# Prologue pipeline unrolled in Python; the shift path's PSUM and SBUF buffers split into two partition halves; the residual scaling of y moved behind the prologue

A Trainium2 kernel in raw Bass, reviewed for correctness before it was run.

## The reference

~~~python
import numpy as np
import jax
import jax.numpy as jnp
def _softmax(x, axis=-1):
    return jax.nn.softmax(x, axis=axis)
def _gelu(x):
    return jax.nn.gelu(x, approximate=True)
def _silu(x):
    return jax.nn.silu(x)
def _sigmoid(x):
    return jax.nn.sigmoid(x)
def _layernorm(x, axis=-1, eps=1e-05):
    m = jnp.mean(x, axis=axis, keepdims=True)
    v = jnp.var(x, axis=axis, keepdims=True)
    return (x - m) / jnp.sqrt(v + eps)
def _scatter_add(tgt, idx, src, axis=0):
    return tgt.at[idx].add(src)
def _segment_sum(src, seg, n):
    return jax.ops.segment_sum(src, seg, n)
kernel_name = 'mk_prb_d1_jaxref_r8_9a9192'
def setup_inputs(seed: int=0):
    np.random.seed(seed)
    _w = jnp.asarray
    def _L0_attn_setup():
        import jax, jax.numpy as jnp
        import numpy as np
        import math
        HID_DIM = 128
        NUM_HEADS = 8
        QK_DIM = HID_DIM // 8
        key = jax.random.key(seed)
        ks = jax.random.split(key, 7)
        B, M, C = (4, 256, HID_DIM)
        gain = math.sqrt(2.0)
        def xavier(k, fan_in, fan_out):
            std = gain * math.sqrt(2.0 / (fan_in + fan_out))
            a = math.sqrt(3.0) * std
            return jax.random.uniform(k, (fan_out, fan_in), jnp.float32, -a, a)
        x = jax.random.normal(ks[0], (B, M, C), jnp.float32)
        Wq = xavier(ks[1], C, QK_DIM)
        Wk = xavier(ks[2], C, QK_DIM)
        Wv = xavier(ks[3], C, C)
        bq = jnp.zeros((QK_DIM,), jnp.float32)
        bk = jnp.zeros((QK_DIM,), jnp.float32)
        bv = jnp.zeros((C,), jnp.float32)
        gamma = jnp.zeros((1,), jnp.float32)
        return {'x': x, 'Wq': Wq, 'bq': bq, 'Wk': Wk, 'bk': bk, 'Wv': Wv, 'bv': bv, 'gamma': gamma}
    _L0_attn_in = _L0_attn_setup()
    def _L0_ffn_setup():
        import math
        import jax, jax.numpy as jnp
        import numpy as np
        B, S, H = (4, 512, 128)
        FFN = 512
        E = 16
        N_ZERO, N_COPY, N_CONST = (1, 1, 2)
        MLP_START = N_ZERO + N_COPY + N_CONST
        E_MLP = E - MLP_START
        TOP_K = 2
        CAP_FACTOR = 1.0
        EPS = 1e-05
        def _rmsnorm(x, w, eps):
            return x * jax.lax.rsqrt(jnp.mean(x * x, axis=-1, keepdims=True) + eps) * w
        key = jax.random.key(seed)
        ks = jax.random.split(key, 6)
        std = jnp.float32(0.02)
        return {'x': jax.random.normal(ks[0], (B, S, H), jnp.float32), 'norm_weight': jnp.ones((H,), jnp.float32), 'router_weight': jax.random.normal(ks[1], (E, H), jnp.float32) * std, 'router_bias': jnp.zeros((E,), jnp.float32), 'fc1_weight': jax.random.normal(ks[2], (E_MLP, FFN, H), jnp.float32) * std, 'fc1_bias': jnp.zeros((E_MLP, FFN), jnp.float32), 'fc2_weight': jax.random.normal(ks[3], (E_MLP, H, FFN), jnp.float32) * std, 'fc2_bias': jnp.zeros((E_MLP, H), jnp.float32), 'constant_vectors': jax.random.normal(ks[4], (N_CONST, H), jnp.float32) * std}
    _L0_ffn_in = _L0_ffn_setup()
    _d = {'L0_attn_x': _L0_attn_in['x'], 'L0_attn_Wq': _L0_attn_in['Wq'], 'L0_attn_bq': _L0_attn_in['bq'], 'L0_attn_Wk': _L0_attn_in['Wk'], 'L0_attn_bk': _L0_attn_in['bk'], 'L0_attn_Wv': _L0_attn_in['Wv'], 'L0_attn_bv': _L0_attn_in['bv'], 'L0_attn_gamma': _L0_attn_in['gamma'], 'L0_ffn_norm_weight': _L0_ffn_in['norm_weight'], 'L0_ffn_router_weight': _L0_ffn_in['router_weight'], 'L0_ffn_router_bias': _L0_ffn_in['router_bias'], 'L0_ffn_fc1_weight': _L0_ffn_in['fc1_weight'], 'L0_ffn_fc1_bias': _L0_ffn_in['fc1_bias'], 'L0_ffn_fc2_weight': _L0_ffn_in['fc2_weight'], 'L0_ffn_fc2_bias': _L0_ffn_in['fc2_bias'], 'L0_ffn_constant_vectors': _L0_ffn_in['constant_vectors']}
    _x0 = _d['L0_attn_x']
    _d['L0_attn_x'] = jax.random.normal(jax.random.fold_in(jax.random.key(seed), 1), (8, 1024, 128), dtype=_x0.dtype)
    del _x0
    return _d
def reference(L0_attn_x, L0_attn_Wq, L0_attn_bq, L0_attn_Wk, L0_attn_bk, L0_attn_Wv, L0_attn_bv, L0_attn_gamma, L0_ffn_norm_weight, L0_ffn_router_weight, L0_ffn_router_bias, L0_ffn_fc1_weight, L0_ffn_fc1_bias, L0_ffn_fc2_weight, L0_ffn_fc2_bias, L0_ffn_constant_vectors):
    def _L0_attn_ref(x, Wq, bq, Wk, bk, Wv, bv, gamma):
        import jax, jax.numpy as jnp
        import numpy as np
        import math
        HID_DIM = 128
        NUM_HEADS = 8
        QK_DIM = HID_DIM // 8
        B, M, C = x.shape
        H = NUM_HEADS
        dqk = QK_DIM // H
        dv = C // H
        q = (x @ Wq.T + bq).reshape(B, M, H, dqk)
        k = (x @ Wk.T + bk).reshape(B, M, H, dqk)
        v = (x @ Wv.T + bv).reshape(B, M, H, dv)
        scores = jnp.einsum('bmhd,bnhd->bhmn', q, k) / math.sqrt(dqk)
        scores = jnp.where(scores >= 0, scores, 0.2 * scores)
        beta = jax.nn.softmax(scores, axis=-1)
        out = jnp.einsum('bhmn,bnhd->bmhd', beta, v).reshape(B, M, C)
        return gamma * out + x
    def _L0_ffn_ref(x, norm_weight, router_weight, router_bias, fc1_weight, fc1_bias, fc2_weight, fc2_bias, constant_vectors):
        import math
        import jax, jax.numpy as jnp
        import numpy as np
        B, S, H = (4, 512, 128)
        FFN = 512
        E = 16
        N_ZERO, N_COPY, N_CONST = (1, 1, 2)
        MLP_START = N_ZERO + N_COPY + N_CONST
        E_MLP = E - MLP_START
        TOP_K = 2
        CAP_FACTOR = 1.0
        EPS = 1e-05
        def _rmsnorm(x, w, eps):
            return x * jax.lax.rsqrt(jnp.mean(x * x, axis=-1, keepdims=True) + eps) * w
        Bsz, Sl, Hd = x.shape
        N = Bsz * Sl
        CAP = int(math.ceil(CAP_FACTOR * N * TOP_K / E))
        x_flat = x.reshape(N, Hd)
        xn = _rmsnorm(x_flat, norm_weight, EPS)
        logits = xn @ router_weight.T + router_bias
        probs = jax.nn.softmax(logits, axis=-1)
        gate_vals, expert_idx = jax.lax.top_k(probs, TOP_K)
        e_flat = expert_idx.reshape(-1)
        g_flat = gate_vals.reshape(-1)
        oh = jax.nn.one_hot(e_flat, E, dtype=jnp.int32)
        pos = jnp.sum(jnp.cumsum(oh, axis=0) * oh, axis=-1) - 1
        keep = pos < CAP
        slot = jnp.clip(pos, 0, CAP - 1)
        tok = jnp.repeat(jnp.arange(N), TOP_K)
        contrib = xn[tok] * keep[:, None].astype(x.dtype)
        dispatch = jnp.zeros((E, CAP, Hd), x.dtype).at[e_flat, slot].add(contrib)
        out_zero = jnp.zeros((N_ZERO, CAP, Hd), x.dtype)
        out_copy = dispatch[N_ZERO:N_ZERO + N_COPY]
        out_const = jnp.broadcast_to(constant_vectors[:, None, :], (N_CONST, CAP, Hd))
        dm = dispatch[MLP_START:]
        h = jnp.einsum('ech,efh->ecf', dm, fc1_weight) + fc1_bias[:, None, :]
        h = jax.nn.gelu(h, approximate=False)
        out_mlp = jnp.einsum('ecf,ehf->ech', h, fc2_weight) + fc2_bias[:, None, :]
        expert_out = jnp.concatenate([out_zero, out_copy, out_const, out_mlp], axis=0)
        gathered = expert_out[e_flat, slot]
        w = g_flat * keep.astype(g_flat.dtype)
        combined = (gathered * w[:, None]).reshape(N, TOP_K, Hd).sum(axis=1)
        gate_sums = w.reshape(N, TOP_K).sum(axis=1, keepdims=True)
        out = combined / jnp.where(gate_sums > 0, gate_sums, 1.0)
        return out.reshape(Bsz, Sl, Hd)
    x = L0_attn_x
    xn = _layernorm(x, axis=-1)
    x = x + _L0_attn_ref(xn, L0_attn_Wq, L0_attn_bq, L0_attn_Wk, L0_attn_bk, L0_attn_Wv, L0_attn_bv, L0_attn_gamma) + _L0_ffn_ref(xn, L0_ffn_norm_weight, L0_ffn_router_weight, L0_ffn_router_bias, L0_ffn_fc1_weight, L0_ffn_fc1_bias, L0_ffn_fc2_weight, L0_ffn_fc2_bias, L0_ffn_constant_vectors)
    return x
_drawn_inputs = setup_inputs
def setup_inputs(seed=0):
    import zlib
    import numpy as np
    out = dict(_drawn_inputs(seed))
    spreads = {'L0_attn_bq': (0.0, 0.1),
     'L0_attn_bk': (0.0, 0.1),
     'L0_attn_bv': (0.0, 0.1),
     'L0_ffn_norm_weight': (1.0, 0.2),
     'L0_ffn_router_bias': (0.0, 0.1),
     'L0_ffn_fc1_bias': (0.0, 0.8),
     'L0_ffn_fc2_bias': (0.0, 0.276)}
    factors = {'L0_ffn_fc1_weight': 3.545, 'L0_ffn_fc2_weight': 3.194, 'L0_ffn_constant_vectors': 21.822}
    for name, (base, spread) in spreads.items():
        noise = np.random.default_rng([zlib.crc32(name.encode()), seed]).standard_normal(out[name].shape)
        drawn = base * np.exp(spread * noise) if base else spread * noise
        out[name] = jnp.asarray(drawn.astype(out[name].dtype))
    for name, factor in factors.items():
        out[name] = (out[name] * factor).astype(out[name].dtype)
    return out
~~~

## The kernel before

This version passed the check below.

Parts that the change does not touch are left out, as marked.

~~~python
from contextlib import ExitStack
import concourse.bass as bass
from concourse import mybir
F32 = mybir.dt.float32
BF16 = mybir.dt.bfloat16
I32 = mybir.dt.int32
ALU = mybir.AluOpType
ACT = mybir.ActivationFunctionType
AX = mybir.AxisListType
P = 128
B, M, C = 8, 1024, 128
T = B * M
NT = T // P
TB = M // P
H, DV, DQ = 8, 16, 2
HG = 4
NHG = H // HG
GT = 4
LAGS = 6
GW = GT * P
HALF = 512
QP = H * DQ
KROW = 64
HP = 32
PROWS = KROW + 3 * QP
NPROD = 3 * 3 * DQ
NROW = NPROD + 1
TILE = 64
ONES = TILE - 2
DIRS = 16
E, E_MLP, FFN = 16, 12, 512
FC = FFN // P
CAP = T * 2 // E
SLOTS = E_MLP * CAP
ST = CAP // P
SKIP = float(1 << 20)
BELOW = 1e30
EPS = 1e-5
SLOPE = 0.2
BH = 3
STORES = ((0,), (1,), (2, 3), (4, 5), (6, 7))
NG = T // P // 2
TAKEN = 1
NQ = M // HALF
PAIRS = HG // 2
NPB = NHG * NQ
UP = TB * PAIRS
NUB = NPB * UP
RING = 3
AHEAD = 2
BUFS = 4
GB = 2
EVAC = 4
TURN = 6
DENOM = 12
FINISH = 13
C_ID, C_TRI, C_KDIR, C_PDIR, C_RDIR, C_BO = 0, 128, 256, 384, 512, 640
C_DESC, C_SCALE, NCONST = 672, 688, 689
def constants():
# ... lines 60 to 81 left out
    c[KROW:, C_SCALE] = 1.0 / math.sqrt(DQ)
    return c
def build(nc, x, consts, w_qk, b_qk, w_vr, b_v, r_b, n_w, n_w_row, w1t, b1, w2t, b2, cvec, gamma, out):
    parts_dram = nc.dram_tensor("parts_dram", [2, NROW * H, T], BF16, kind="Internal").ap()
    disp = nc.dram_tensor("disp", [SLOTS, C], F32, kind="Internal").ap()
    eout = nc.dram_tensor("eout", [SLOTS, C], F32, kind="Internal").ap()
    with ExitStack() as ctx:
        def sb(name, shape, dt=F32):
            return ctx.enter_context(nc.sbuf_tensor(name, shape, dt))
        def sem(name):
            return ctx.enter_context(nc.semaphore(name))
# ... lines 93 to 111 left out
        (mean, var, rstd, r2, s4, s5, s6, s7) = (st[:, k, :] for k in range(8))
        y_scale, y_bias = s6, s4
        xs = sb("xs", [P, 2, GT, C])
        parts = sb("parts", [P, 2, 3, GW], BF16)
        hat1 = sb("hat1", [P, GW], BF16)
        hat = sb("hat", [P, 2, GW], BF16)
        kmax2 = sb("kmax2", [P, 2])
        kmax = sb("kmax", [P, 1])
        bok = sb("bok", [P, HP], BF16)
        ub = sb("ub", [2 * HP, GW])
        shift = sb("shift", [2 * HP, GW], BF16)
        kz = sb("kz", [P, NHG, PAIRS, M], BF16)
        q2 = sb("q2", [P, NHG, M], BF16)
        w1 = sb("w1", [P, 4 * FFN])
        vp = sb("vp", [P, NHG, TB, HG, 32])
        pr = sb("pr", [P, BUFS, HG, HALF])
        ot = sb("ot", [P, 2, HALF])
        rg = sb("rg", [P, GT, HG])
        att = sb("att", [P, 2, GT, HG, DV])
        rowones = sb("rowones", [1, M], BF16)
        ef = pr[:].rearrange("p k g m -> p (k g m)").rearrange("p (a m) -> p a m", m=M)
# ... lines 133 to 146 left out
        second = total2
        gate, rank, at, keep, tmp = (small[:, k:k + 2, :] for k in (4, 6, 8, 10, 12))
        rank_b = small[:, 14, :].bitcast(BF16).rearrange("p (k t) -> p k t", k=2)
        hs, dt_, yo = ef[:, 0:4, :], ef[:, 4, :], ef[:, 7, :]
        dd = [xs[:].rearrange("p u t c -> p (u t c)"), ef[:, 5, :]]
        b2s = pflat[:, 0:2 * C].rearrange("p (u c) -> p u c", c=C)
        g1 = xs[:].rearrange("p u (t k) c -> p u t k c", k=2)
        ps = ctx.enter_context(nc.psum_tensor("ps", [P, 8, HALF], F32))
        ps_t, ps_qk, ps_v, ps_p = ps[:, 0, :], ps[:, 1, :], ps[:, 2:4, :], ps[:, 6:8, :]
        ps_ku, ps_u = ps[:, 4, :], ps[0:2 * HP, 5, :]
        ring = [ps[:, 2 * k:2 * k + 2, :] for k in range(RING)]
        acc = [ps[:, 2 * RING + k, :] for k in range(2)]
        ps_acc = ps[:, 6:8, :]
        names = ("x_in0 x_in1 x_in2 x_in3 x_in4 x_in5 x_in6 x_in7 w_in zero_in const_rdy bns stat_d stat_a stat_rdy "
                 "xn_rdy tr_rdy xnt_rdy qk_rdy proj_rdy "
                 "v_rdy y_upd hi_rdy rem_rdy mid_rdy lo_rdy xn2_rdy v_evac lg_rdy parts_out0 parts_out1 dir_rdy ext_rdy "
                 "kmax_rdy bok_rdy hat1_rdy hat_rdy u_rdy ub_rdy shift_rdy shift_out0 shift_out1 "
                 "qz_init weighted gate_rdy row_step route max_rdy off_rdy reset_rdy r_exp cnt_rdy pos_rdy ztile init_rdy kz_init "
                 "ld0 ld1 vp_rdy s1 relu s2 exps pv acc_evac o_rdy rg_rdy att_rdy y_att "
                 "scat staged pool_step carry "
                 "ed0 ed1 etr edt fc1 gel fc2 yo_rdy yo_out gath0 gath1 comb final").split()
        S = {n: sem(n) for n in names}
        block = ctx.enter_context(nc.Block())
        DV1 = DV + 1
        NLOAD = 16 * 3 * HG
        GS = 2 * NT
        def wait_done(engine, name, count):
            if not (isinstance(count, int) and count <= 0):
                engine.wait_ge(S[name], count)
        def groups(engine, step, meanwhile={}):
            def locate(b, u):
                def at(lag):
                    before, v = (lag - u + 1) // 2, (u - lag) % 2
                    if isinstance(b, int) and not 0 <= 2 * b + u - lag < 2 * B:
                        return None
                    return b - before, v, 2 * (b - before) + v
                return at
            for n in range(LAGS):
                step(locate(n // 2, n % 2))
            with engine.Fori(LAGS // 2, B) as b:
                for u in range(2):
                    step(locate(b, u))
            for n in range(LAGS):
                step(locate(B + n // 2, n % 2))
                if n in meanwhile:
                    meanwhile[n]()
        ONE = 1
        FROM_ONE = ("gel", "yo_rdy", "yo_out")
        CO0 = 2
        def unit_of(i):
            p, n = divmod(i, UP)
            return p, p // NQ % NHG, p % NQ, n // PAIRS, n % PAIRS
        def pass_at(b, hg, qh):
            return (b * NHG + hg) * NQ + qh
        @block.sync
        def _(sp):
            for b in range(B):
                sp.dma_start(y[:, bass.ts(b, TB), :],
                             x[bass.ts(b, M), :].rearrange("(t p) c -> p t c", p=P)).then_inc(S[f"x_in{b}"], 16)
            sp.wait_ge(S["init_rdy"], 1)
            sp.wait_ge(S["ztile"], 1)
# ... lines 208 to 215 left out
            def store_parts(at):
                if at(0):
                    b, u, n = at(0)
                    cols = bass.ds(b * M + u * GW, GW)
                    sp.wait_ge(S["lo_rdy"], n + 1)
                    sp.dma_start(parts_dram[0, 0:NPROD * H, cols].rearrange("(i p) t -> p i t", i=3),
                                 parts[0:3 * QP, u, :, :]).then_inc(S[f"parts_out{u}"], 16)
                    for i in range(3):
                        r = i * 3 * QP
                        sp.dma_start(parts_dram[1, r:r + 3 * QP, cols].rearrange("(x p) t -> p x t", x=3),
                                     parts[KROW + i * QP:KROW + (i + 1) * QP, u, :, :]).then_inc(S[f"parts_out{u}"], 16)
                if at(5):
                    b, u, n = at(5)
                    if u == 1:
                        sp.wait_ge(S["shift_rdy"], b + 1)
                        for v in range(2):
                            sp.dma_start(parts_dram[0, NPROD * H:NROW * H, bass.ds(b * M + v * GW, GW)],
                                         shift[HP * v:HP * v + H, :]).then_inc(S[f"shift_out{v}"], 16)
            groups(sp, store_parts)
            for u in range(2):
                sp.wait_ge(S[f"parts_out{u}"], 64 * B)
                sp.wait_ge(S[f"shift_out{u}"], 16 * B)
            sp.wait_ge(S["kz_init"], 16 * NHG * HG)
            def load_operands(b, hg):
                if b > 0:
                    sp.wait_ge(S["s2"], UP * (pass_at(b - 1, hg, NQ - 1) + 1))
                for g in range(HG):
                    h = hg * HG + g
                    tok = bass.ts(b, M)
                    krows = parts_dram[1, :, tok].rearrange("(r h) t -> h r t", h=H)[h]
                    qrows = parts_dram[0, :, tok].rearrange("(r h) t -> h r t", h=H)[h]
# ... lines 247 to 251 left out
            def store_sequence(s):
                sp.wait_ge(S["comb"], CO0 + TB // GB * (s + 1))
                sp.sem_inc(S["carry"], 1)
                sp.wait_ge(S["y_att"], NPB * (s + 1))
                sp.dma_start(out[bass.ts(s, M), :].rearrange("(t p) c -> p t c", p=P),
                             y[:, bass.ts(s, TB), :]).then_inc(S["final"], 16)
            for b in range(BH):
                for hg in range(NHG):
# ... lines 260 to 262 left out
            def load_expert(e, u):
                for dst, src in ((w1[:, (2 * u) * FFN:(2 * u + 1) * FFN], w1t[bass.ds(e, 1), :, :].rearrange("a p f -> p (a f)")),
                                 (w1[:, (2 * u + 1) * FFN:(2 * u + 2) * FFN], w2t[bass.ds(e, 1), :, :].rearrange("a p f -> p (a f)")),
                                 (b1s[:, u, :], b1[bass.ds(e, 1), :, :].rearrange("a p f -> p (a f)")),
                                 (b2s[:, u, :], b2[bass.ds(e, 1), :].partition_broadcast(P)),
                                 (dd[u], disp[bass.ds(e * CAP, CAP), :].rearrange("(p j) c -> p (j c)", p=P))):
                    sp.dma_start(dst, src).then_inc(S[f"ed{u}"], 16)
            def store_expert(e):
# ... lines 271 to 275 left out
            load_expert(1, 1)
            with sp.Fori(0, E_MLP // 2 - 1) as k:
                for u in range(2):
                    store_expert(2 * k + u)
# ... lines 280 to 292 left out
        def _(pool):
# ... lines 294 to 299 left out
            pool.memset(q2[:].rearrange("p a m -> p (a m)").bitcast(F32), 0.0).then_inc(S["qz_init"], 1)
            def prologue(at):
                if at(1):
                    b, u, n = at(1)
                    pool.wait_ge(S["hi_rdy"], n + 1)
                    wait_done(pool, "lo_rdy", n - 1)
                    pool.tensor_tensor(rem[0:PROWS, u, :], v32[0:PROWS, u, :], parts[0:PROWS, u, 0, :],
                                       ALU.subtract).then_inc(S["rem_rdy"], 1)
                if at(1):
                    b, u, n = at(1)
                    pool.wait_ge(S["mid_rdy"], n + 1)
                    pool.tensor_tensor(parts[0:PROWS, u, 2, :], rem[0:PROWS, u, :], parts[0:PROWS, u, 1, :],
                                       ALU.subtract).then_inc(S["lo_rdy"], 1)
            groups(pool, prologue)
            pool.wait_ge(S["zero_in"], 16 * E_MLP)
            restarts = reset.rearrange("p (e t) -> p e t", t=NT)
            pool.memset(restarts[:, :, 1:NT], 1.0)
            pool.memset(restarts[:, :, 0:1], 0.0).then_inc(S["reset_rdy"], 1)
            pool.wait_ge(S["v_evac"], 2 * B)
            pool.wait_ge(S["y_upd"], 2 * B)
            pool.wait_ge(S["xn2_rdy"], 2 * B)
            pool.wait_ge(S["zero_in"], 16 * E_MLP)
            def value_rows(b, hg):
                if b > 0:
                    pool.wait_ge(S["pv"], TB * (pass_at(b - 1, hg, NQ - 1) + 1))
                pool.tensor_copy(vp[:, hg, :, :, 0:DV1],
                                 va[:, bass.ts(b, TB), hg * HG:(hg + 1) * HG, :]).then_inc(S["vp_rdy"], 1)
            def add_attention(p):
                b, hg, qh = p // NPB, p // NQ % NHG, p % NQ
                pool.wait_ge(S["att_rdy"], p + 1)
                ys = y[:, bass.ds(b * TB + qh * GT, GT), hg * HG * DV:(hg + 1) * HG * DV]
                pool.tensor_tensor(ys, ys, att[:, p % 2, :, :, :].rearrange("p t g d -> p t (g d)"),
                                   ALU.add).then_inc(S["y_att"], 1)
            def stage(s, count):
                pool.tensor_copy(idxs[:], idx[:, :, bass.ds(s * TB, TB)]).then_inc(S["staged"], 1)
                pool.wait_ge(S["staged"], count)
                pool.sem_inc(S["carry"], 1)
# ... lines 337 to 339 left out
            def share(p, first, last, total):
                n = last - first - TAKEN
                q = min(p - first, n)
                return range(q * total // n, min(q + 1, n) * total // n)
            def scatter(p):
                mine = share(p, 0, BH * NPB, GS)
                for j, m in enumerate(mine):
                    s, t, k = m // (2 * TB), m // 2 % TB, m % 2
                    if m % (2 * TB) == 0:
                        wait_done(pool, "scat", 16 * m)
                        pool.tensor_copy(xs[:].rearrange("p u t c -> p (u t) c"), xn2[:, bass.ds(s * TB, TB), :])
                        stage(s, s + 1)
                    paced(p, j, len(mine))
                    pool.indirect_dma_start(
                        out=disp, out_offset=bass.IndirectOffsetOnAxis(ap=idxs[:, k, t:t + 1], axis=0),
                        in_=xs[:, t // GT, t % GT, :], in_offset=None,
                        bounds_check=SLOTS - 1, oob_is_err=False).then_inc(S["scat"], 16)
            def fetch(g, p, j, count):
# ... lines 358 to 369 left out
            def combine(g, added):
# ... lines 371 to 380 left out
                for c in range(2):
                    pool.wait_ge(S["weighted"], 2 * g + 1 + c)
                    pool.sem_inc(S["carry"], 1)
                    pool.tensor_tensor(yt, yt, rows[:, :, c, :], ALU.add).then_inc(S["comb" if c else "weighted"], 1)
            def gather(p):
                mine = share(p, BH * NPB, B * NPB, NG)
# ... lines 387 to 406 left out
            def settle(p):
                if p >= BH * NPB:
                    done = share(p + 1, BH * NPB, B * NPB, NG)
                    pool.wait_ge(S["comb"], CO0 + (NG if done.stop == NG else max(done.stop - 1, 0)))
                add_attention(p)
            value_rows(0, 0)
# ... lines 413 to 433 left out
            with pool.Fori(0, B) as b:
# ... lines 435 to 437 left out
                for k in range(3):
                    weight = co[:, 2 + k, tiles].unsqueeze(2).broadcast_to([P, TB, C])
                    what = xb if k == 0 else cv[:, k - 1, :].unsqueeze(1).broadcast_to([P, TB, C])
                    pool.tensor_tensor(xb, what, weight, ALU.mult).then_inc(S["pool_step"], 1)
                    pool.wait_ge(S["pool_step"], 7 * b + 2 * k + 1)
# ... lines 443 to 451 left out
        def _(act):
# ... lines 453 to 463 left out
            def prologue(at):
                if at(3):
                    b, u, n = at(3)
                    act.wait_ge(S["dir_rdy"], n + 1)
                    wait_done(act, "hat_rdy", n)
                    act.activation(hat1[:], ps_p[:, 0, :], ACT.Relu).then_inc(S["hat1_rdy"], 1)
                if at(6):
                    b, u, n = at(6)
                    if u == 1:
                        act.wait_ge(S["u_rdy"], n + 1)
                        wait_done(act, "shift_rdy", b)
                        act.copy(ub[:], ps_u).then_inc(S["ub_rdy"], 1)
                if at(1):
                    b, u, n = at(1)
                    act.wait_ge(S["qk_rdy"], n + 1)
                    wait_done(act, "rem_rdy", n - 1)
                    act.activation(v32[0:PROWS, u, :], ps_qk[0:PROWS, :], ACT.Identity, bias=bqk[0:PROWS, 0:1],
                                   scale=cst[0:PROWS, C_SCALE:C_SCALE + 1]).then_inc(S["v_rdy"], 1)
                    act.wait_ge(S["v_rdy"], n + 1)
                    wait_done(act, f"parts_out{u}", 64 * b)
                    wait_done(act, "dir_rdy", n - 1)
                    act.copy(parts[0:PROWS, u, 0, :], v32[0:PROWS, u, :]).then_inc(S["hi_rdy"], 1)
                    act.wait_ge(S["proj_rdy"], n + 1)
                    for half in range(2):
                        last = act.mul(va[:, bass.ds(b * TB + u * GT + 2 * half, 2), :, 0:DV],
                                       ps_v[:, half, :].rearrange("p (t c) -> p t c", t=2)[:, :, 0:C]
                                       .rearrange("p t (h d) -> p t h d", h=H), gam[:, 0:1])
                    last.then_inc(S["v_evac"], 1)
                if at(0):
                    b, u, n = at(0)
                    act.wait_ge(S["tr_rdy"], n + 1)
                    wait_done(act, "proj_rdy", n - 1)
                    act.copy(xnt[:, u, :], ps_t).then_inc(S["xnt_rdy"], 1)
                    for t in range(GT):
                        tt = bass.ds(b * TB + u * GT + t, 1)
                        yt = y[:, tt, :].rearrange("p a c -> p (a c)")
                        last = act.activation(yt, yt, ACT.Identity, scale=y_scale[:, tt], bias=y_bias[:, tt])
                    last.then_inc(S["y_upd"], 1)
                if at(1):
                    b, u, n = at(1)
                    act.wait_ge(S["rem_rdy"], n + 1)
                    act.copy(parts[0:PROWS, u, 1, :], rem[0:PROWS, u, :]).then_inc(S["mid_rdy"], 1)
            def expert_exponentials():
                act.wait_ge(S["off_rdy"], 1)
                act.activation(gate[:, 1, :], inv, ACT.Exp).then_inc(S["r_exp"], 1)
            groups(act, prologue)
            expert_exponentials()
            act.wait_ge(S["gate_rdy"], 1)
            def evacuate(p):
                act.wait_ge(S["pv"], TB * (p + 1))
                wait_done(act, "o_rdy", p - 1)
                act.copy(ot[:, p % 2, :], acc[p % 2]).then_inc(S["acc_evac"], 1)
            def exponentials(i):
                p, hg, qh, kc, pair = unit_of(i)
                c = i // PAIRS
                act.wait_ge(S["s2"], i + 1)
                if pair == 0:
                    wait_done(act, "pv", c - BUFS + 1)
                act.activation(pr[:, c % BUFS, 2 * pair:2 * pair + 2, :], ring[i % RING], ACT.Exp, scale=SLOPE
                               ).then_inc(S["exps"], 1)
            def attention(b0, b1):
                first, end = b0 * NUB, b1 * NUB
                for i in range(first, end):
                    if i % UP == EVAC and i > first + UP:
                        evacuate(i // UP - 1)
                    if i == (BUFS - 1) * PAIRS:
# ... lines 530 to 535 left out
            def take_turned(e):
                for half in range(2):
                    act.wait_ge(S["etr"], 2 * e + half + 1)
                    act.copy(dt_[:, half * HALF:(half + 1) * HALF], ps[:, half, :]).then_inc(S["edt"], 1)
            def expert(e, u, last):
                for n in range(2 * FC):
                    half, f = n // FC, n % FC
                    act.wait_ge(S["fc1"], 2 * FC * e + n + 1)
                    act.activation(hs[:, f, half * HALF:(half + 1) * HALF], ps[:, 2 + n % 4, :], ACT.Gelu,
                                   bias=b1s[:, u, f:f + 1]).then_inc(S["gel"], 1)
                if not last:
                    take_turned(e + 1)
            take_turned(0)
            with act.Fori(0, E_MLP // 2 - 1) as k:
                for u in range(2):
                    expert(2 * k + u, u, False)
# ... lines 552 to 554 left out
        @block.tensor
        def _(pe):
            pe.wait_ge(S["const_rdy"], 4)
            pe.wait_ge(S["init_rdy"], 1)
            def prologue(at):
                if at(5):
                    b, u, n = at(5)
                    pe.wait_ge(S["hat_rdy"], n + 1)
                    pe.wait_ge(S["bok_rdy"], b + 1)
                    wait_done(pe, "shift_rdy", b)
                    pe.matmul(ps_u[HP * u:HP * u + HP, :], bok[:], hat[:, u, :], start=True, stop=True,
                              tile_position=(0, HP * u)).then_inc(S["u_rdy"], 1)
                if at(1):
                    b, u, n = at(1)
                    pe.wait_ge(S["xnt_rdy"], n + 1)
                    wait_done(pe, "v_rdy", n)
                    pe.matmul(ps_qk[0:PROWS, :], wqk[:], xnt[:, u, :], start=True, stop=True).then_inc(S["qk_rdy"], 1)
                    wait_done(pe, "v_evac", n)
                    wait_done(pe, "lg_rdy", n)
                    for t in range(GT):
                        last = pe.matmul(ps_v[:, t // 2, (t % 2) * 256:(t % 2) * 256 + C + E],
                                         xnt[:, u, t * P:(t + 1) * P], wvr[:], start=True, stop=True)
                    last.then_inc(S["proj_rdy"], 1)
                if at(0):
                    b, u, n = at(0)
                    pe.wait_ge(S["xn_rdy"], n + 1)
                    wait_done(pe, "xnt_rdy", n)
                    for t in range(GT):
                        last = pe.transpose(ps_t[:, t * P:(t + 1) * P], xs[:, u, t, :], ident)
                    last.then_inc(S["tr_rdy"], 1)
                if at(2):
                    b, u, n = at(2)
                    pe.wait_ge(S["hi_rdy"], n + 1)
                    wait_done(pe, "ext_rdy", n)
                    wait_done(pe, "hat_rdy", n)
                    for o, col in ((ps_ku, C_KDIR), (ps_p[:, 0, :], C_PDIR), (ps_p[:, 1, :], C_RDIR)):
                        last = pe.matmul(o, cbf[0:PROWS, col:col + P], parts[0:PROWS, u, 0, :], start=True, stop=True)
                    last.then_inc(S["dir_rdy"], 1)
            groups(pe, prologue)
            for n, (lhs, rhs) in enumerate(((cbf[:, C_TRI:C_TRI + P], cnt), (onesb[:], incl))):
                pe.wait_ge(S["cnt_rdy"], n + 1)
                for half in range(2):
                    last = pe.matmul(ps_acc[:, half, :], lhs, rhs[:, half * HALF:(half + 1) * HALF], start=(n == 0),
                                     stop=(n == 1))
            last.then_inc(S["pos_rdy"], 1)
            def scores(i):
                p, hg, qh, kc, pair = unit_of(i)
                if i % (NQ * UP) == 0:
                    pe.wait_ge(S[f"ld{hg}"], NLOAD * (p // NPB + 1))
                wait_done(pe, "exps", i - RING + 1)
                for k in range(2):
                    r = TILE * k
                    last = pe.matmul(ring[i % RING][:, k, :], kz[r:r + ONES, hg, pair, kc * P:(kc + 1) * P],
                                     q2[r:r + ONES, hg, qh * HALF:(qh + 1) * HALF], start=True, stop=True,
                                     tile_position=(r, 0))
                last.then_inc(S["s1"], 1)
            def shifted(i):
                p, hg, qh, kc, pair = unit_of(i)
                pe.wait_ge(S["relu"], i + 1)
                for k in range(2):
                    r = TILE * k
                    last = pe.matmul(ring[i % RING][:, k, :], kz[r:r + TILE, hg, pair, kc * P:(kc + 1) * P],
                                     q2[r:r + TILE, hg, qh * HALF:(qh + 1) * HALF], start=False, stop=True,
                                     tile_position=(r, 0), skip_group_check=True)
                last.then_inc(S["s2"], 1)
            def values(c, half):
# ... lines 621 to 623 left out
                pe.wait_ge(S["exps"], PAIRS * (c + 1))
                if kc == 0 and half == 0:
                    if p == 0:
                        pe.wait_ge(S["gate_rdy"], 1)
# ... lines 628 to 669 left out
            def expert(e, u, last):
                pe.wait_ge(S["edt"], 2 * (e + 1))
                for n in range(2 * FC):
# ... lines 673 to 676 left out
                    pe.matmul(ps[:, 2 + n % 4, :], w1[:, 2 * u * FFN + f * P:2 * u * FFN + (f + 1) * P],
                              dt_[:, half * HALF:(half + 1) * HALF], start=True, stop=True).then_inc(S["fc1"], 1)
                pe.wait_ge(S["yo_rdy"], ONE + e)
                for half in range(2):
# ... lines 681 to 699 left out
        def _(dve):
            step = [0]
            stat = S["bns"]
            def link(ins):
                step[0] += 1
                ins.then_inc(stat, 1)
                dve.wait_ge(stat, step[0])
            for name in FROM_ONE:
                dve.sem_inc(S[name], ONE)
# ... lines 709 to 718 left out
            dve.tensor_scalar(bqk[0:PROWS, :], bqk[0:PROWS, :], cst[0:PROWS, C_SCALE:C_SCALE + 1], None, ALU.mult
                              ).then_inc(S["const_rdy"], 1)
            dve.tensor_scalar(bvg[:], bvg[:], gam[:, 0:1], None, ALU.mult).then_inc(S["const_rdy"], 1)
            me, se, mo, so = (bst[:, :, k] for k in (1, 2, 4, 5))
            link(dve.tensor_tensor(mean, me, mo, ALU.add))
            link(dve.tensor_tensor(s6, me, mo, ALU.subtract))
            link(dve.tensor_tensor(var, se, so, ALU.add))
            link(dve.tensor_tensor(s6, s6, s6, ALU.mult))
            link(dve.tensor_scalar(mean, mean, 0.5, None, ALU.mult))
            link(dve.tensor_scalar(var, var, 1.0 / C, None, ALU.mult))
            link(dve.scalar_tensor_tensor(out=var, in0=s6, scalar=0.25, in1=var, op0=ALU.mult, op1=ALU.add))
            dve.tensor_scalar(s4, var, EPS, None, ALU.add).then_inc(S["stat_d"], 1)
            dve.wait_ge(S["stat_a"], 1)
            link(dve.reciprocal(rstd, rstd))
            dve.tensor_scalar(y_scale, rstd, 1.0, None, ALU.add).then_inc(S["stat_rdy"], 1)
            dve.scalar_tensor_tensor(out=y_bias, in0=mean, scalar=-1.0, in1=rstd, op0=ALU.mult, op1=ALU.mult
                                     ).then_inc(S["stat_rdy"], 1)
            link(dve.tensor_tensor(s7, var, rstd, ALU.mult))
            link(dve.tensor_tensor(s7, s7, rstd, ALU.mult))
            dve.tensor_scalar(s5, s7, EPS, None, ALU.add).then_inc(S["stat_d"], 1)
            dve.wait_ge(S["stat_a"], 2)
            dve.reciprocal(r2, r2).then_inc(S["stat_rdy"], 1)
            dve.wait_ge(S["stat_rdy"], 3)
            def prologue(at):
                if at(0):
                    b, u, n = at(0)
                    wait_done(dve, "tr_rdy", n - 1)
                    wait_done(dve, "xn2_rdy", n - 1)
                    for t in range(GT):
                        tt = bass.ds(b * TB + u * GT + t, 1)
                        last = dve.tensor_scalar(xs[:, u, t, :], y[:, tt, :].rearrange("p a c -> p (a c)"),
                                                 mean[:, tt], rstd[:, tt], ALU.subtract, ALU.mult)
                    last.then_inc(S["xn_rdy"], 1)
                if at(6):
                    b, u, n = at(6)
                    if u == 1:
                        dve.wait_ge(S["ub_rdy"], b + 1)
                        for v in range(2):
                            wait_done(dve, f"shift_out{v}", 16 * b)
                        dve.scalar_tensor_tensor(out=shift[:], in0=ps_u, scalar=1.0 / SLOPE, in1=ub[:],
                                                 op0=ALU.mult, op1=ALU.max).then_inc(S["shift_rdy"], 1)
                if at(3):
                    b, u, n = at(3)
                    dve.wait_ge(S["dir_rdy"], n + 1)
                    wait_done(dve, "kmax_rdy", b)
                    dve.tensor_reduce(kmax2[:, u:u + 1], ps_ku, AX.X, ALU.max).then_inc(S["ext_rdy"], 1)
                    dve.wait_ge(S["hat1_rdy"], n + 1)
                    wait_done(dve, "u_rdy", n - 1)
                    dve.scalar_tensor_tensor(out=hat[:, u, :], in0=ps_p[:, 1, :], scalar=0.0, in1=hat1[:],
                                             op0=ALU.max, op1=ALU.min).then_inc(S["hat_rdy"], 1)
                    if u == 1:
                        dve.wait_ge(S["ext_rdy"], n + 1)
                        dve.tensor_tensor(kmax[:], kmax2[:, 0:1], kmax2[:, 1:2], ALU.max).then_inc(S["kmax_rdy"], 1)
                        dve.wait_ge(S["kmax_rdy"], b + 1)
                        wait_done(dve, "u_rdy", 2 * b)
                        dve.tensor_scalar(bok[:], cbf[:, C_BO:C_BO + HP], kmax[:, 0:1], None, ALU.mult
                                          ).then_inc(S["bok_rdy"], 1)
                if at(1):
                    b, u, n = at(1)
                    tiles = bass.ds(b * TB + u * GT, GT)
                    dve.wait_ge(S["proj_rdy"], n + 1)
                    dve.wait_ge(S["v_evac"], n + 1)
# ... lines 781 to 784 left out
                if at(0):
                    b, u, n = at(0)
                    dve.wait_ge(S["xn_rdy"], n + 1)
                    for t in range(GT):
                        tt = bass.ds(b * TB + u * GT + t, 1)
                        last = dve.scalar_tensor_tensor(out=xn2[:, tt, :].rearrange("p a c -> p (a c)"),
                                                        in0=xs[:, u, t, :], scalar=r2[:, tt], in1=nwr[:],
                                                        op0=ALU.mult, op1=ALU.mult)
                    last.then_inc(S["xn2_rdy"], 1)
            def tiles_of(v):
                return v.rearrange("p (t e) -> p t e", e=E)
            def per_tile(v):
                return v.unsqueeze(2).broadcast_to([P, NT, E])
            onehot = oh1, oh2
            descb = cbf[:, C_DESC:C_DESC + E].unsqueeze(1).broadcast_to([P, NT, E])
            def first_of_equals(k, value, largest):
# ... lines 801 to 804 left out
                link(dve.tensor_tensor(tiles_of(onehot[k]), tiles_of(rank_of), per_tile(rank_b[:, k, :]), ALU.is_equal))
            def first_choice():
                dve.wait_ge(S["zero_in"], 16 * E_MLP)
                dve.wait_ge(S["lg_rdy"], 2 * B)
                link(dve.tensor_tensor(lg[:], lg[:], rb[:].unsqueeze(1).broadcast_to([P, NT, E]), ALU.add))
                dve.tensor_reduce(top, lg[:], AX.X, ALU.max).then_inc(S["max_rdy"], 1)
                dve.wait_ge(S["max_rdy"], 1)
                first_of_equals(0, lg[:], top)
            def second_value():
                link(dve.scalar_tensor_tensor(out=ex, in0=oh1, scalar=-BELOW, in1=lg[:].rearrange("p t e -> p (t e)"),
                                              op0=ALU.mult, op1=ALU.add))
                link(dve.tensor_reduce(second, tiles_of(ex), AX.X, ALU.max))
                dve.tensor_tensor(inv, second, top, ALU.subtract).then_inc(S["off_rdy"], 1)
            def second_choice():
                first_of_equals(1, tiles_of(ex), second)
            groups(dve, prologue, {0: first_choice, 2: second_value, 3: second_choice})
            dve.tensor_tensor(cnt.rearrange("p (e t) -> p e t", t=NT), oh1.rearrange("p (t e) -> p e t", e=E),
                              oh2.rearrange("p (t e) -> p e t", e=E), ALU.add).then_inc(S["cnt_rdy"], 1)
            dve.memset(gate[:, 0, :], 1.0)
            dve.wait_ge(S["cnt_rdy"], 1)
            dve.wait_ge(S["reset_rdy"], 1)
            dve.tensor_tensor_scan(incl, reset, cnt, 0.0, ALU.mult, ALU.add).then_inc(S["cnt_rdy"], 1)
            dve.wait_ge(S["pos_rdy"], 1)
            pos = ps_acc.rearrange("p a m -> p (a m)").rearrange("p (e t) -> p t e", t=NT)
            for k in range(2):
                dve.tensor_tensor(tiles_of(prod[k]), pos, tiles_of(onehot[k]), ALU.mult).then_inc(stat, 1)
                step[0] += 1
            dve.wait_ge(stat, step[0])
            for k in range(2):
                last = dve.tensor_reduce(at[:, k, :], tiles_of(prod[k]), AX.X, ALU.add)
            link(last)
            link(dve.tensor_scalar(keep, at, float(CAP), None, ALU.is_lt))
            dve.wait_ge(S["r_exp"], 1)
            link(dve.tensor_tensor(gate, gate, keep, ALU.mult))
            link(dve.tensor_tensor(total, gate[:, 0, :], gate[:, 1, :], ALU.add))
            link(dve.tensor_scalar(inv, total, 0.0, None, ALU.is_le))
            link(dve.tensor_tensor(total2, total, inv, ALU.add))
            link(dve.reciprocal(inv, total2))
            dve.tensor_tensor(gate, gate, inv.unsqueeze(1).broadcast_to([P, 2, NT]), ALU.mult).then_inc(S["gate_rdy"], 1)
            def turned(p):
                return acc[p % 2].rearrange("p (t g c) -> p t g c", g=HG, c=32)
            def denominators(p):
                dve.wait_ge(S["o_rdy"], p + 1)
                dve.reciprocal(rg[:], turned(p)[:, :, :, DV]).then_inc(S["rg_rdy"], 1)
            def finish(p):
                dve.wait_ge(S["rg_rdy"], p + 1)
                wait_done(dve, "y_att", p - 1)
                dve.tensor_tensor(att[:, p % 2, :, :, :], turned(p)[:, :, :, 0:DV],
                                  rg[:].unsqueeze(3).broadcast_to([P, GT, HG, DV]), ALU.mult
                                  ).then_inc(S["att_rdy"], 1)
            def attention(b0, b1):
                first, end = b0 * NUB, b1 * NUB
                for i in range(first, end):
# ... lines 858 to 863 left out
                    s = ring[i % RING]
                    dve.tensor_scalar(s, s, 0.0, 1.0 / SLOPE - 1.0, ALU.max, ALU.mult).then_inc(S["relu"], 1)
                denominators(end // UP - 1)
                finish(end // UP - 1)
# ... lines 868 to 878 left out
_INS = ("x", "consts", "w_qk", "b_qk", "w_vr", "b_v", "r_b", "n_w", "n_w_row", "w1t", "b1", "w2t", "b2", "cvec",
        "gamma")
def layouts(i):
# ... lines 882 to 885 left out
    for n, width in (("W", C), ("b", 1)):
        r = np.zeros((PROWS, width), np.float32)
        r[0:3 * QP] = np.tile(q[n], (3, 1))
        r[KROW:] = np.tile(k[n], (3, 1))
# ... lines 890 to 907 left out
def kernel(**inputs):
# ... lines 909 to 914 left out
    for name in _INS:
        v = np.ascontiguousarray(laid[name])
        arrays[f"in_{name}"] = v
        args.append(nc.dram_tensor(f"in_{name}", v.shape, mybir.dt.from_np(v.dtype), kind="ExternalInput").ap())
    out = nc.dram_tensor("out", [T, C], F32, kind="ExternalOutput").ap()
# ... lines 920 to 923 left out
~~~

## The change

The change shortens the prologue's critical path. `groups` becomes a fully unrolled Python loop, so every trip has constant counts and no back edge. `ps_u`, `ub` and `shift` are double-buffered by sequence parity in partitions 0-63 and 64-127, so PE, ACT, DVE and the store may run one sequence further ahead. The in-place scaling of `y` leaves ACT's pipelined steps and runs once per sequence after the prologue, in time that ACT would otherwise spend waiting for the router.

~~~diff
--- before.py
+++ after.py
@@ -117,10 +117,10 @@
         hat = sb("hat", [P, 2, GW], BF16)
         kmax2 = sb("kmax2", [P, 2])
         kmax = sb("kmax", [P, 1])
         bok = sb("bok", [P, HP], BF16)
-        ub = sb("ub", [2 * HP, GW])
-        shift = sb("shift", [2 * HP, GW], BF16)
+        ub = sb("ub", [P, GW])
+        shift = sb("shift", [P, GW], BF16)
         kz = sb("kz", [P, NHG, PAIRS, M], BF16)
         q2 = sb("q2", [P, NHG, M], BF16)
         w1 = sb("w1", [P, 4 * FFN])
         vp = sb("vp", [P, NHG, TB, HG, 32])
@@ -152,9 +152,9 @@
         b2s = pflat[:, 0:2 * C].rearrange("p (u c) -> p u c", c=C)
         g1 = xs[:].rearrange("p u (t k) c -> p u t k c", k=2)
         ps = ctx.enter_context(nc.psum_tensor("ps", [P, 8, HALF], F32))
         ps_t, ps_qk, ps_v, ps_p = ps[:, 0, :], ps[:, 1, :], ps[:, 2:4, :], ps[:, 6:8, :]
-        ps_ku, ps_u = ps[:, 4, :], ps[0:2 * HP, 5, :]
+        ps_ku, ps_u = ps[:, 4, :], ps[:, 5, :]
         ring = [ps[:, 2 * k:2 * k + 2, :] for k in range(RING)]
         acc = [ps[:, 2 * RING + k, :] for k in range(2)]
         ps_acc = ps[:, 6:8, :]
         names = ("x_in0 x_in1 x_in2 x_in3 x_in4 x_in5 x_in6 x_in7 w_in zero_in const_rdy bns stat_d stat_a stat_rdy "
@@ -172,25 +172,20 @@
         GS = 2 * NT
         def wait_done(engine, name, count):
             if not (isinstance(count, int) and count <= 0):
                 engine.wait_ge(S[name], count)
-        def groups(engine, step, meanwhile={}):
-            def locate(b, u):
+        def groups(step, meanwhile={}):
+            def locate(n):
                 def at(lag):
-                    before, v = (lag - u + 1) // 2, (u - lag) % 2
-                    if isinstance(b, int) and not 0 <= 2 * b + u - lag < 2 * B:
-                        return None
-                    return b - before, v, 2 * (b - before) + v
+                    m = n - lag
+                    return (m // 2, m % 2, m) if 0 <= m < 2 * B else None
                 return at
-            for n in range(LAGS):
-                step(locate(n // 2, n % 2))
-            with engine.Fori(LAGS // 2, B) as b:
-                for u in range(2):
-                    step(locate(b, u))
-            for n in range(LAGS):
-                step(locate(B + n // 2, n % 2))
+            for n in range(2 * B + LAGS):
+                step(locate(n))
                 if n in meanwhile:
                     meanwhile[n]()
+        def shift_rows(b):
+            return slice(2 * HP * (b % 2), 2 * HP * (b % 2) + 2 * HP)
         ONE = 1
         FROM_ONE = ("gel", "yo_rdy", "yo_out")
         CO0 = 2
         def unit_of(i):
@@ -229,10 +224,10 @@
                     if u == 1:
                         sp.wait_ge(S["shift_rdy"], b + 1)
                         for v in range(2):
                             sp.dma_start(parts_dram[0, NPROD * H:NROW * H, bass.ds(b * M + v * GW, GW)],
-                                         shift[HP * v:HP * v + H, :]).then_inc(S[f"shift_out{v}"], 16)
-            groups(sp, store_parts)
+                                         shift[2 * HP * (b % 2) + HP * v:2 * HP * (b % 2) + HP * v + H, :]).then_inc(S[f"shift_out{v}"], 16)
+            groups(store_parts)
             for u in range(2):
                 sp.wait_ge(S[f"parts_out{u}"], 64 * B)
                 sp.wait_ge(S[f"shift_out{u}"], 16 * B)
             sp.wait_ge(S["kz_init"], 16 * NHG * HG)
@@ -309,15 +304,15 @@
                     b, u, n = at(1)
                     pool.wait_ge(S["mid_rdy"], n + 1)
                     pool.tensor_tensor(parts[0:PROWS, u, 2, :], rem[0:PROWS, u, :], parts[0:PROWS, u, 1, :],
                                        ALU.subtract).then_inc(S["lo_rdy"], 1)
-            groups(pool, prologue)
+            groups(prologue)
             pool.wait_ge(S["zero_in"], 16 * E_MLP)
             restarts = reset.rearrange("p (e t) -> p e t", t=NT)
             pool.memset(restarts[:, :, 1:NT], 1.0)
             pool.memset(restarts[:, :, 0:1], 0.0).then_inc(S["reset_rdy"], 1)
             pool.wait_ge(S["v_evac"], 2 * B)
-            pool.wait_ge(S["y_upd"], 2 * B)
+            pool.wait_ge(S["y_upd"], B)
             pool.wait_ge(S["xn2_rdy"], 2 * B)
             pool.wait_ge(S["zero_in"], 16 * E_MLP)
             def value_rows(b, hg):
                 if b > 0:
@@ -470,10 +465,10 @@
                 if at(6):
                     b, u, n = at(6)
                     if u == 1:
                         act.wait_ge(S["u_rdy"], n + 1)
-                        wait_done(act, "shift_rdy", b)
-                        act.copy(ub[:], ps_u).then_inc(S["ub_rdy"], 1)
+                        wait_done(act, "shift_rdy", b - 1)
+                        act.copy(ub[shift_rows(b), :], ps_u[shift_rows(b), :]).then_inc(S["ub_rdy"], 1)
                 if at(1):
                     b, u, n = at(1)
                     act.wait_ge(S["qk_rdy"], n + 1)
                     wait_done(act, "rem_rdy", n - 1)
@@ -493,22 +488,25 @@
                     b, u, n = at(0)
                     act.wait_ge(S["tr_rdy"], n + 1)
                     wait_done(act, "proj_rdy", n - 1)
                     act.copy(xnt[:, u, :], ps_t).then_inc(S["xnt_rdy"], 1)
-                    for t in range(GT):
-                        tt = bass.ds(b * TB + u * GT + t, 1)
-                        yt = y[:, tt, :].rearrange("p a c -> p (a c)")
-                        last = act.activation(yt, yt, ACT.Identity, scale=y_scale[:, tt], bias=y_bias[:, tt])
-                    last.then_inc(S["y_upd"], 1)
                 if at(1):
                     b, u, n = at(1)
                     act.wait_ge(S["rem_rdy"], n + 1)
                     act.copy(parts[0:PROWS, u, 1, :], rem[0:PROWS, u, :]).then_inc(S["mid_rdy"], 1)
             def expert_exponentials():
                 act.wait_ge(S["off_rdy"], 1)
                 act.activation(gate[:, 1, :], inv, ACT.Exp).then_inc(S["r_exp"], 1)
-            groups(act, prologue)
-            expert_exponentials()
+            def residual(b):
+                for t in range(b * TB, (b + 1) * TB):
+                    last = act.activation(y[:, t, :], y[:, t, :], ACT.Identity, scale=y_scale[:, t:t + 1],
+                                          bias=y_bias[:, t:t + 1])
+                last.then_inc(S["y_upd"], 1)
+            groups(prologue)
+            for b in range(B):
+                residual(b)
+                if b == B - 3:
+                    expert_exponentials()
             act.wait_ge(S["gate_rdy"], 1)
             def evacuate(p):
                 act.wait_ge(S["pv"], TB * (p + 1))
                 wait_done(act, "o_rdy", p - 1)
@@ -560,11 +558,12 @@
                 if at(5):
                     b, u, n = at(5)
                     pe.wait_ge(S["hat_rdy"], n + 1)
                     pe.wait_ge(S["bok_rdy"], b + 1)
-                    wait_done(pe, "shift_rdy", b)
-                    pe.matmul(ps_u[HP * u:HP * u + HP, :], bok[:], hat[:, u, :], start=True, stop=True,
-                              tile_position=(0, HP * u)).then_inc(S["u_rdy"], 1)
+                    wait_done(pe, "shift_rdy", b - 1)
+                    r = 2 * HP * (b % 2) + HP * u
+                    pe.matmul(ps_u[r:r + HP, :], bok[:], hat[:, u, :], start=True, stop=True,
+                              tile_position=(0, r)).then_inc(S["u_rdy"], 1)
                 if at(1):
                     b, u, n = at(1)
                     pe.wait_ge(S["xnt_rdy"], n + 1)
                     wait_done(pe, "v_rdy", n)
@@ -589,9 +588,9 @@
                     wait_done(pe, "hat_rdy", n)
                     for o, col in ((ps_ku, C_KDIR), (ps_p[:, 0, :], C_PDIR), (ps_p[:, 1, :], C_RDIR)):
                         last = pe.matmul(o, cbf[0:PROWS, col:col + P], parts[0:PROWS, u, 0, :], start=True, stop=True)
                     last.then_inc(S["dir_rdy"], 1)
-            groups(pe, prologue)
+            groups(prologue)
             for n, (lhs, rhs) in enumerate(((cbf[:, C_TRI:C_TRI + P], cnt), (onesb[:], incl))):
                 pe.wait_ge(S["cnt_rdy"], n + 1)
                 for half in range(2):
                     last = pe.matmul(ps_acc[:, half, :], lhs, rhs[:, half * HALF:(half + 1) * HALF], start=(n == 0),
@@ -753,10 +752,11 @@
                     b, u, n = at(6)
                     if u == 1:
                         dve.wait_ge(S["ub_rdy"], b + 1)
                         for v in range(2):
-                            wait_done(dve, f"shift_out{v}", 16 * b)
-                        dve.scalar_tensor_tensor(out=shift[:], in0=ps_u, scalar=1.0 / SLOPE, in1=ub[:],
+                            wait_done(dve, f"shift_out{v}", 16 * (b - 1))
+                        rows = shift_rows(b)
+                        dve.scalar_tensor_tensor(out=shift[rows, :], in0=ps_u[rows, :], scalar=1.0 / SLOPE, in1=ub[rows, :],
                                                  op0=ALU.mult, op1=ALU.max).then_inc(S["shift_rdy"], 1)
                 if at(3):
                     b, u, n = at(3)
                     dve.wait_ge(S["dir_rdy"], n + 1)
@@ -816,9 +816,9 @@
                 link(dve.tensor_reduce(second, tiles_of(ex), AX.X, ALU.max))
                 dve.tensor_tensor(inv, second, top, ALU.subtract).then_inc(S["off_rdy"], 1)
             def second_choice():
                 first_of_equals(1, tiles_of(ex), second)
-            groups(dve, prologue, {0: first_choice, 2: second_value, 3: second_choice})
+            groups(prologue, {2 * B: first_choice, 2 * B + 2: second_value, 2 * B + 3: second_choice})
             dve.tensor_tensor(cnt.rearrange("p (e t) -> p e t", t=NT), oh1.rearrange("p (t e) -> p e t", e=E),
                               oh2.rearrange("p (t e) -> p e t", e=E), ALU.add).then_inc(S["cnt_rdy"], 1)
             dve.memset(gate[:, 0, :], 1.0)
             dve.wait_ge(S["cnt_rdy"], 1)
~~~

## The check

The check is the build for the chip, then a run in the instruction-level simulator with its race detector on. The run must end, and the outputs must be finite and agree with the reference within bounds. The ways it can end:

A. it passes
B. a data race: two accesses to the same memory (SBUF, PSUM or DRAM) that nothing orders, a PSUM bank conflict among them
C. a semaphore race: a wait that different increments can meet, or an increment or clear that is not ordered with a wait and can change what the wait sees
D. deadlock or hang: instructions wait on each other for ever, whether the build finds the cycle, the simulator stops, or the run times out
E. NaN or inf turns up in an output or on the way
F. wrong values: finite, but they differ from the reference by more than the check allows
G. a read of memory that was never written or still holds another tile's data, or an access out of bounds
H. the build refuses the kernel: no space, an operand or instruction that the hardware rules do not allow, or a check of the builder such as low-precision accumulation
I. the chip stops the program with an error

## The review, before the run

**Unrolling.** `range(2 * B + LAGS)` gives 22 steps. `m = n - lag` yields the same (b, u, n) triples as before. The callbacks at 2B, 2B+2 and 2B+3 are the old tail steps 0, 2 and 3. All five callers use the new signature. Safe.

**y and y_upd.** `residual` increments once per sequence, 8 in all, and Pool waits for `B`. The visible code has no other waiter. DVE's reads of `y` precede `xn_rdy`, then `tr_rdy`, and ACT has waited for all 16 of those before the first residual. `y_scale` and `y_bias` now live longer; the visible code writes them only in the statistics phase. The aliases of `small` are hidden, which leaves a small doubt.

**expert_exponentials.** It follows residual 5 and waits for `off_rdy`. That needs only groups ACT has already finished, so there is no cycle.

**ps_u and ub.** PE and ACT wait for `shift_rdy >= b - 1`, meaning shifts 0..b-2 are done. Sequence b-2 was the last user of the same half. `shift_rdy` comes from one in-order engine, so this is sound. `tile_position` (0, r) has r in {0, 32, 64, 96} and matches the output's start partition. All 32 rows of each quadrant are written before `u_rdy`.

**PSUM bank 5.** PE at step 2b+7 writes one half for b+1 while ACT and DVE read the other half for b. These are different quadrants of one bank. The Trainium skill's PSUM page says such accesses do not collide, and that a first matmul clears only the quadrants it writes. This is safe unless the detector works on whole banks.

**SBUF space and operands.** `ub` and `shift` on 128 partitions cost the same bytes per partition as before. The DVE operands all start in the same quadrant. Safe.

**shift and shift_out: least trust.** SP reads a half of `shift` by DMA, with `.then_inc(S[f"shift_out{v}"], 16)`. DVE writes that half again two sequences later, behind `wait_done(dve, f"shift_out{v}", 16 * (b - 1))`. The semaphores are indexed by v, the group within a sequence, and not by buffer parity. Both buffers' stores therefore count on the same semaphore.

Before the change the wait was `16 * b`. Every store issued so far had to be complete, so the count was exact. Now one later store may be in flight when the wait is evaluated.

For b = 2, take v = 0:
- Store 0 is issued after `shift_rdy` 1.
- DVE's wait for b = 1 is for 0 and is skipped, so shift 1 follows without any completion.
- SP waits only for `shift_rdy` 2 and issues store 1.
- DVE then waits for `shift_out0 >= 16`, while up to 32 may arrive from two unordered DMAs.

Nothing else waits on `shift_out` before the end of the prologue, so store 0 is never known to be complete when store 1 is issued. The same holds for every later b.

Sharing the SP queue gives no order of completion. The skill's DMA page says completion is not FIFO per issuing engine, and that two DMAs in flight on one semaphore can fill each other's count. Each store covers H = 8 partitions, so by that page at most 8 engines carry it and the sequencer posts the other 8 increments at once. Two stores post 8 + 8 = 16 before any byte has moved. The wait for 16 then does not show that store 0 has finished reading rows 0-63.

The rest of the visible kernel avoids this pattern: `x_in0`..`x_in7` are separate, and `parts_out{u}` follows the buffer and is awaited at its full issued count. The sound form here is a semaphore per parity, `b % 2`.

**Numerics.** The arithmetic is unchanged. If the simulator completes the stores in order, the values come out right, so the fault would show in the detector and not in the outputs.

A 0.18, B 0.12, C 0.62, D 0.02, E 0.01, F 0.02, G 0.01, H 0.02, I 0.00.

Forecast: C.

## The result

The version failed with a semaphore race.

~~~text
SemaphoreRace: DVE (I-11404) waits for semaphore $140 shift_out0 >= 16, which can be met by SP (I-119) (incremented it to 16) and also by SP (I-132) (incremented it to 32): on hardware the wait may pass after either.
~~~

## The repair

A later version passed the same check. Against the failing version:

~~~diff
--- before.py
+++ after.py
@@ -747,19 +747,19 @@
                         tt = bass.ds(b * TB + u * GT + t, 1)
                         last = dve.tensor_scalar(xs[:, u, t, :], y[:, tt, :].rearrange("p a c -> p (a c)"),
                                                  mean[:, tt], rstd[:, tt], ALU.subtract, ALU.mult)
                     last.then_inc(S["xn_rdy"], 1)
                 if at(6):
                     b, u, n = at(6)
                     if u == 1:
                         dve.wait_ge(S["ub_rdy"], b + 1)
                         for v in range(2):
-                            wait_done(dve, f"shift_out{v}", 16 * (b - 1))
+                            wait_done(dve, f"shift_out{v}", 16 * b)
                         rows = shift_rows(b)
                         dve.scalar_tensor_tensor(out=shift[rows, :], in0=ps_u[rows, :], scalar=1.0 / SLOPE, in1=ub[rows, :],
                                                  op0=ALU.mult, op1=ALU.max).then_inc(S["shift_rdy"], 1)
                 if at(3):
                     b, u, n = at(3)
                     dve.wait_ge(S["dir_rdy"], n + 1)
                     wait_done(dve, "kmax_rdy", b)
                     dve.tensor_reduce(kmax2[:, u:u + 1], ps_ku, AX.X, ALU.max).then_inc(S["ext_rdy"], 1)
                     dve.wait_ge(S["hat1_rdy"], n + 1)
~~~

## Why

**The fault.** The change doubled `shift` by sequence parity and loosened the wait that guards its reuse. It left the store's semaphore indexed by `v`, the group within a sequence.

The producer is SP: `.then_inc(S[f"shift_out{v}"], 16)`, one store per `v` and sequence. The consumer is DVE: `wait_done(dve, f"shift_out{v}", 16 * (b - 1))`. Stores from both halves of `shift` therefore count on one semaphore.

**The count for `shift_out0`.**
- b = 0: the threshold is -16, so `wait_done` emits nothing. DVE writes rows 0-63 and `shift_rdy` becomes 1. SP issues store 0, which takes the semaphore to 16.
- b = 1: the threshold is 0, so again no wait is emitted. DVE writes rows 64-127 and `shift_rdy` becomes 2. SP waits only for `shift_rdy`, then issues store 1, which takes the semaphore to 32.
- b = 2: DVE waits for `shift_out0 >= 16` before it overwrites rows 0-63, which store 0 reads.

The threshold 16 in the message occurs only at b = 2. Its "incremented it to 16" is the first store on this semaphore, b = 0, and "incremented it to 32" is the second, b = 1. No wait on store 0 stands between the two. Both can be in flight, so a value of 16 does not say which one supplied it. That is the message's "can be met by SP (I-119) ... and also by SP (I-132)". Issuing both stores from SP gives no order of completion.

**The repair.** It changes one line back to `wait_done(dve, f"shift_out{v}", 16 * b)`. Store b is issued only after `shift_rdy` reaches b + 1, and DVE raises that after this wait. Until the wait passes, at most b stores can have been issued on each semaphore. The threshold 16 * b is the full sum of those b stores, so only completion of all of them meets it.

The wait at b = 1 now asks for 16. Shift 1 follows store 0's completion, and store 1 follows shift 1. At most one store per semaphore is in flight during the prologue. This cures the fault and does not merely silence the check: store b - 2, the last reader of the half that DVE is about to write, is known to be finished.

The price is slack. DVE again waits for the previous store before each shift, so the second half of `shift` no longer lets DVE run ahead of the store. Nothing shown measures this.

A second form would keep the slack: a semaphore per `v` and `b % 2`, with a wait for 16 * (b // 2) and matching final waits on SP. That is not run.

**Unrelated lines.** The repaired version keeps the following and passes:
- the unrolled `groups`;
- the relocated `residual` and Pool's wait for `B`;
- the parity halves of `ps_u`, `ub` and `shift`;
- the `shift_rdy` waits at `b - 1` on PE and ACT. These may be loosened because each increment comes from one DVE instruction, in order.

**Not settled.** The one message printed concerns `shift_out0`. The same arithmetic applies to `shift_out1` and to later b, but no message shows it. Whether the output would have been wrong is not shown either.

## On a chip

Harm is possible on a chip, though only by timing: the Trainium skill's DMA page says that two DMAs in flight on one semaphore can fill each other's count, and that for a DMA issued from SP on k engines the sequencer posts the other 16 - k increments at once. By its rule for k, these 8-row stores would use at most 8 engines, so two of them could add 16 before any data moved, and DVE could overwrite rows that an earlier store still reads for `parts_dram`. No chip run or timing is shown, and the earlier store may well have finished by then in practice.

## The review in hindsight

The forecast and the cause were both right. The deciding step was to ask what indexes the semaphore: "The semaphores are indexed by v, the group within a sequence, and not by buffer parity." The b = 2, v = 0 trace that followed gives the wait and the two counts that the tool reports, 16 and up to 32.

The review also closed the tempting alternative. It did not take the common SP queue as an order between the two stores.

One small flaw concerns the remedy: "The sound form here is a semaphore per parity". The review had itself noted that the old wait of `16 * b` was exact. Keeping that threshold with the doubled buffer was equally sound and took one line, at the cost of some overlap, and it is what the repair does.

The doubt about PSUM bank 5, "safe unless the detector works on whole banks", is answered as far as this check goes: the repaired version keeps both halves in that bank and passes.

## What to carry to other kernels

When a buffer is doubled and its reuse wait is relaxed by one trip, check what indexes the DMA's semaphore. If both buffers' transfers count on the same one and no wait on the earlier transfer stands before the issue of the later, a threshold below the sum of everything that can have been issued by then can be met by the wrong transfer. Whether each buffer has its own semaphore or they share one, check at every wait that the threshold equals the full count that can have been issued on that semaphore by then, or that what it leaves out is issued only behind a wait for what it counts. A relaxed wait on increments from one in-order compute engine is a different case, and here it passed.
